# A change to a kernel

A Trainium2 kernel in Tile. Each change is traced through the code before it is run; then its result is given, and at the end why.

## The kernel

This version passes the check below.

~~~python
from contextlib import ExitStack
import concourse.bass as bass
import concourse.tile as tile
from concourse import mybir
from concourse.masks import make_identity
from concourse._compat import with_exitstack
FP = mybir.dt.float32
AF = mybir.ActivationFunctionType
ALU = mybir.AluOpType
AX = mybir.AxisListType
P = 128
N = 64
D = 512
K = D // P
H = 8
TT = 2
T = TT * P
EPS = 1e-5
@with_exitstack
def kernel_body(ctx: ExitStack, tc: tile.TileContext, a: dict, out: bass.AP):
    nc = tc.nc
    x_d, adj_d, adjT_d = a["x"], a["adj"], a["adjT"]
    n_tok = x_d.shape[0]
    n_blk = n_tok // T
    const = ctx.enter_context(tc.tile_pool(name="const", bufs=1))
    wpool = ctx.enter_context(tc.tile_pool(name="weights", bufs=1))
    big = ctx.enter_context(tc.tile_pool(name="big", bufs=2))
    med = ctx.enter_context(tc.tile_pool(name="med", bufs=3))
    small = ctx.enter_context(tc.tile_pool(name="small", bufs=4))
    ps_tr = ctx.enter_context(tc.tile_pool(name="ps_tr", bufs=2, space=bass.MemoryType.PSUM))
    ps_mm = ctx.enter_context(tc.tile_pool(name="ps_mm", bufs=3, space=bass.MemoryType.PSUM))
    ps_sc = ctx.enter_context(tc.tile_pool(name="ps_sc", bufs=2, space=bass.MemoryType.PSUM))
    ps_sm = ctx.enter_context(tc.tile_pool(name="ps_sm", bufs=1, space=bass.MemoryType.PSUM))
    def load(b: int):
        x = big.tile([P, TT, D], FP, tag="x", name=f"x_{b}", bufs=3)
        nc.sync.dma_start(x, x_d[b * T : (b + 1) * T, :].rearrange("(t p) d -> p t d", p=P))
        adj = med.tile([P, TT, N], FP, tag="adj", name=f"adj_{b}")
        nc.sync.dma_start(adj, adj_d[b * T : (b + 1) * T, :].rearrange("(t p) j -> p t j", p=P))
        adjT = med.tile([P, TT, N], FP, tag="adjT", name=f"adjT_{b}")
        nc.sync.dma_start(adjT, adjT_d[b * T : (b + 1) * T, :].rearrange("(t p) j -> p t j", p=P))
        return x, adj, adjT
    first = load(0)
    def weight(name: str, cols: int, engine):
        w = wpool.tile([P, K, cols], FP, tag=name, name=name)
        engine.dma_start(w, a[name].rearrange("(k p) o -> p k o", p=P))
        return w
    def column(name: str):
        c = const.tile([P, K], FP, tag=name, name=name)
        nc.scalar.dma_start(c, a[name])
        return c
    def row(name: str):
        r = const.tile([P, D], FP, tag=name, name=name)
        nc.scalar.dma_start(r, a[name].to_broadcast([P, D]))
        return r
    places = {"q": "L3_Wk2", "k": "L2_Wo", "qT": "L3_Wk0", "kT": "L3_Wk1"}
    def factor(ap, which: str, layer: int):
        w = wpool.tile([P, K, D], FP, tag=places[which], name=f"{which}_{layer}")
        nc.scalar.dma_start(w, ap.rearrange("(k p) o -> p k o", p=P))
        return w
    f0 = [factor(a["L0_Wqk"][:, i * D : (i + 1) * D], c, 0) for i, c in enumerate("qk")]
    w0v = weight("L0_Wv", D, nc.scalar)
    mcol = const.tile([P, n_tok // P], FP, tag="mcol", name="mcol")
    nc.scalar.dma_start(mcol, a["maskcol"])
    b1q, b1k, b1v = column("L1_bq"), column("L1_bk"), row("L1_bv")
    w1v = weight("L1_Wv", D, nc.scalar)
    b2q, b2k, b2v, b2o = column("L2_bq"), column("L2_bk"), row("L2_bv"), row("L2_bo")
    w2q, w2k, w2v = (weight(f"L2_W{c}", D, nc.scalar) for c in "qkv")
    ident = const.tile([P, P], FP, tag="ident", name="ident")
    make_identity(nc, ident)
    ones_bd = const.tile([P, P], FP, tag="ones_bd", name="ones_bd")
    nc.gpsimd.memset(ones_bd, 0.0)
    eye = const.tile([P, N], FP, tag="eye", name="eye")
    for g in range(2):
        h = slice(g * N, (g + 1) * N)
        nc.vector.memset(ones_bd[h, h], 1.0)
        nc.vector.tensor_copy(eye[h, :], ident[h, h])
    neghalf = const.tile([P, TT], FP, tag="neghalf", name="neghalf")
    nc.gpsimd.memset(neghalf, -0.5)
    msc = const.tile([P, n_tok // P], FP, tag="msc", name="msc")
    nc.vector.tensor_scalar(msc, mcol, float(D) ** -0.5, None, ALU.mult)
    n_bd = 4
    bds = []
    for i in range(n_bd):
        e = const.tile([P, TT, P], FP, tag=f"bd{i}", name=f"bd{i}")
        nc.gpsimd.memset(e, 0.0)
        bds.append(e)
    pbds = []
    for i in range(2):
        e = const.tile([P, TT, H // 2, P], FP, tag=f"pbd{i}", name=f"pbd{i}")
        nc.gpsimd.memset(e, 0.0)
        pbds.append(e)
    turn = [0]
    def next_bd():
        turn[0] += 1
        return bds[turn[0] % n_bd]
    def norm_T(x, name: str):
        stats = small.tile([P, TT, 6], FP, tag="stats", name=f"stats_{name}")
        mv = small.tile([P, TT, 2], FP, tag="mv", name=f"mv_{name}")
        for t in range(TT):
            nc.vector.bn_stats(stats[:, t, :], x[:, t, :])
            nc.vector.bn_aggr(mv[:, t, :], stats[:, t, :])
        ve = small.tile([P, TT], FP, tag="ve", name=f"ve_{name}")
        nc.vector.tensor_scalar(ve, mv[:, :, 1], EPS, None, ALU.add)
        rstd = small.tile([P, TT], FP, tag="rstd", name=f"rstd_{name}")
        nc.gpsimd.tensor_tensor(rstd, ve, neghalf, ALU.pow)
        nmr = small.tile([P, TT], FP, tag="nmr", name=f"nmr_{name}")
        nc.vector.scalar_tensor_tensor(nmr, mv[:, :, 0], -1.0, rstd, ALU.mult, ALU.mult)
        hT = big.tile([P, K, T], FP, tag="hT", name=f"hT_{name}")
        hs = []
        for t in range(TT):
            h = med.tile([P, D], FP, tag="h", name=f"h_{name}_{t}", bufs=6)
            hs.append(h)
            nc.scalar.activation(
                h, x[:, t, :], AF.Relu, bias=nmr[:, t : t + 1], scale=rstd[:, t : t + 1]
            )
            pt = ps_tr.tile([P, K, P], FP, tag="tr", name=f"tr_{name}_{t}")
            for k in range(K):
                nc.tensor.transpose(pt[:, k, :], h[:, k * P : (k + 1) * P], ident)
            nc.vector.tensor_copy(hT[:, :, t * P : (t + 1) * P], pt)
        return hs, hT
    def project_T(hT, w, col0: int, bias, tag: str, name: str):
        y = big.tile([P, K, T], FP, tag=tag, name=f"{tag}_{name}")
        per = D // T
        for m0 in range(0, K, per):
            pm = ps_mm.tile([P, per, T], FP, tag="mm", name=f"pm_{tag}_{name}_{m0}")
            for i in range(per):
                c = col0 + (m0 + i) * P
                for k in range(K):
                    nc.tensor.matmul(
                        pm[:, i, :], w[:, k, c : c + P], hT[:, k, :],
                        start=(k == 0), stop=(k == K - 1),
                    )
            ys = y[:, m0 : m0 + per, :]
            if bias is None:
                nc.scalar.copy(ys, pm)
            else:
                for i in range(per):
                    nc.scalar.activation(
                        ys[:, i, :], pm[:, i, :], AF.Identity,
                        bias=bias[:, m0 + i : m0 + i + 1],
                    )
        return y
    def project(hT, w, t: int, name: str, stop: bool = True):
        pm = ps_mm.tile([P, D], FP, tag="mm", name=f"pm_{name}_{t}")
        for k in range(K):
            nc.tensor.matmul(
                pm, hT[:, k, t * P : (t + 1) * P], w[:, k, :],
                start=(k == 0), stop=stop and k == K - 1,
            )
        return pm
    def products(uT, vT, name: str):
        ps = ps_sc.tile([P, TT, N], FP, tag="sc", name=f"sc_{name}")
        for t in range(TT):
            for g in range(2):
                c = slice(t * P + g * N, t * P + (g + 1) * N)
                for k in range(K):
                    nc.tensor.matmul(
                        ps[g * N : (g + 1) * N, t, :], uT[:, k, c], vT[:, k, c],
                        start=(k == 0), stop=(k == K - 1),
                    )
        return ps
    def graph_sums(e, cols: int, name: str):
        ps = ps_sm.tile([P, cols], FP, tag="sm", name=f"sm_{name}")
        nc.tensor.matmul(ps, ones_bd, e, start=True, stop=True)
        return ps
    def normalised_bd(e, eps: float, name: str):
        den = graph_sums(e.rearrange("p t i -> p (t i)"), TT * N, name)
        r = small.tile([P, TT, N], FP, tag="r", name=f"r_{name}", bufs=2)
        rf = r.rearrange("p t i -> p (t i)")
        if eps:
            nc.vector.tensor_scalar(rf, den, eps, None, ALU.add)
            nc.vector.reciprocal(rf, rf)
        else:
            nc.vector.reciprocal(rf, den)
        bd = next_bd()
        for g in range(2):
            h = slice(g * N, (g + 1) * N)
            nc.vector.tensor_tensor(bd[h, :, h], e[h], r[h], ALU.mult)
        return bd
    def transposed(w, which: str, layer: int):
        wT = wpool.tile([P, K, D], FP, tag=places[f"{which}T"], name=f"{which}T_{layer}")
        for m in range(K):
            pt = ps_tr.tile([P, K, P], FP, tag="tr", name=f"tw_{which}{layer}_{m}")
            for k in range(K):
                nc.tensor.transpose(pt[:, k, :], w[:, k, m * P : (m + 1) * P], ident)
            nc.vector.tensor_copy(wT[:, m, :], pt.rearrange("p k i -> p (k i)"))
        return wT
    def folded(aT, bT, layer: int):
        m = wpool.tile([P, K, D], FP, tag=f"fold{layer}", name=f"fold{layer}")
        for i in range(K):
            pm = ps_mm.tile([P, D], FP, tag="mm", name=f"pf_{layer}_{i}")
            for k in range(K):
                nc.tensor.matmul(
                    pm, aT[:, k, i * P : (i + 1) * P], bT[:, k, :],
                    start=(k == 0), stop=(k == K - 1),
                )
            nc.scalar.copy(m[:, i, :], pm)
        return m
    made0, made1 = [], []
    def setup0():
        qT, kT = (transposed(w, c, 0) for w, c in zip(f0, "qk"))
        return (folded(qT, kT, 0),)
    def setup1():
        qT, kT = (transposed(factor(a[f"L1_W{c}"], c, 1), c, 1) for c in "qk")
        m = folded(kT, qT, 1)
        pu = ps_sm.tile([P, K], FP, tag="sm", name="pu1")
        for i in range(K):
            for k in range(K):
                nc.tensor.matmul(
                    pu[:, i : i + 1], qT[:, k, i * P : (i + 1) * P], b1k[:, k : k + 1],
                    start=(k == 0), stop=(k == K - 1),
                )
        u = const.tile([P, K], FP, tag="u1", name="u1")
        nc.vector.tensor_copy(u, pu)
        bqr = med.tile([P, K, P], FP, tag="pT", name="bqr", bufs=2)
        nc.vector.tensor_copy(bqr, b1q.unsqueeze(2).to_broadcast([P, K, P]))
        pc = ps_mm.tile([P, D], FP, tag="mm", name="pc1")
        for k in range(K):
            nc.tensor.matmul(pc, bqr[:, k, :], kT[:, k, :], start=(k == 0), stop=(k == K - 1))
        c = const.tile([P, D], FP, tag="c1", name="c1")
        nc.scalar.copy(c, pc)
        pd = ps_sm.tile([P, 1], FP, tag="sm", name="pd1")
        for k in range(K):
            nc.tensor.matmul(
                pd, bqr[:, k, :], b1k[:, k : k + 1], start=(k == 0), stop=(k == K - 1)
            )
        d = const.tile([P, 1], FP, tag="d1", name="d1")
        nc.vector.tensor_copy(d, pd)
        return m, u, c, d, weight("L2_Wo", D, nc.scalar), [
            weight(f"L3_Wk{i}", D, nc.scalar) for i in range(3)
        ]
    def layer0(b: int, x, adjT):
        hs, hT = norm_T(x, f"0_{b}")
        if not made0:
            made0.extend(setup0())
        (m0,) = made0
        bd = next_bd()
        for g in range(2):
            h = slice(g * N, (g + 1) * N)
            nc.gpsimd.tensor_tensor(
                bd[h, :, h],
                adjT[h],
                mcol[h, b * TT : (b + 1) * TT].unsqueeze(2).to_broadcast([N, TT, N]),
                ALU.mult,
            )
        w = small.tile([P, TT], FP, tag="w", name=f"w_{b}")
        for t in range(TT):
            pa = ps_mm.tile([P, D], FP, tag="mm", name=f"pa_{b}_{t}")
            nc.tensor.matmul(pa, bd[:, t, :], hs[t], start=True, stop=True)
            agg = med.tile([P, D], FP, tag="agg", name=f"agg_{b}_{t}", bufs=2)
            nc.scalar.copy(agg, pa)
            pg = project(hT, m0, t, f"g0_{b}")
            nc.vector.scalar_tensor_tensor(
                agg, pg, msc[:, b * TT + t : b * TT + t + 1], agg, ALU.mult, ALU.mult,
                accum_out=w[:, t : t + 1],
            )
        wd = small.tile([P, TT, N], FP, tag="e", name=f"wd_{b}")
        nc.vector.tensor_tensor(
            wd,
            eye.unsqueeze(1).to_broadcast([P, TT, N]),
            w.unsqueeze(2).to_broadcast([P, TT, N]),
            ALU.mult,
        )
        wrow = graph_sums(wd.rearrange("p t i -> p (t i)"), TT * N, f"w_{b}")
        mx = small.tile([P, TT], FP, tag="mx0", name=f"mx0_{b}")
        nc.vector.tensor_reduce(
            mx, wrow.rearrange("p (t i) -> p t i", t=TT), AX.X, ALU.max
        )
        nc.vector.tensor_tensor(w, w, mx, ALU.subtract)
        ex = small.tile([P, TT], FP, tag="ex", name=f"ex_{b}")
        nc.scalar.activation(ex, w, AF.Exp)
        tot = graph_sums(ex, TT, f"t_{b}")
        att = small.tile([P, TT], FP, tag="att", name=f"att_{b}")
        nc.vector.reciprocal(att, tot)
        nc.vector.tensor_tensor(att, att, ex, ALU.mult)
        for t in range(TT):
            pv = project(hT, w0v, t, f"v0_{b}")
            nc.vector.scalar_tensor_tensor(
                x[:, t, :], pv, att[:, t : t + 1], x[:, t, :], ALU.mult, ALU.add
            )
    def values(hT, w, bias, name: str):
        v = big.tile([P, TT, D], FP, tag="v", name=f"v_{name}")
        for t in range(TT):
            pv = project(hT, w, t, f"v_{name}")
            nc.vector.tensor_tensor(v[:, t, :], pv, bias, ALU.add)
        return v
    def layer1(b: int, x, adjT):
        hs, hT = norm_T(x, f"1_{b}")
        if not made1:
            made1.extend(setup1())
        m1, u1, c1, d1 = made1[:4]
        gT = project_T(hT, m1, 0, u1, "qT", f"1_{b}")
        be = small.tile([P, TT], FP, tag="be", name=f"be_{b}")
        for t in range(TT):
            hc = med.tile([P, D], FP, tag="agg", name=f"hc_{b}_{t}", bufs=2)
            nc.vector.scalar_tensor_tensor(
                hc, hs[t], 1.0, c1, ALU.mult, ALU.mult, accum_out=be[:, t : t + 1]
            )
        nc.vector.tensor_scalar(be, be, d1, None, ALU.add)
        s = products(gT, hT, f"1_{b}")
        v = values(hT, w1v, b1v, f"1_{b}")
        e = small.tile([P, TT, N], FP, tag="e", name=f"e1_{b}")
        for t in range(TT):
            nc.scalar.activation(e[:, t, :], s[:, t, :], AF.Exp, bias=be[:, t : t + 1])
        nc.vector.tensor_tensor(e, e, adjT, ALU.mult)
        bd = normalised_bd(e, 0.0, f"1_{b}")
        for t in range(TT):
            po = ps_mm.tile([P, D], FP, tag="mm", name=f"po1_{b}_{t}")
            nc.tensor.matmul(po, bd[:, t, :], v[:, t, :], start=True, stop=True)
            nc.vector.tensor_tensor(x[:, t, :], po, x[:, t, :], ALU.add)
    def layer2(b: int, x, adj):
        hq = H // 2
        _, hT = norm_T(x, f"2_{b}")
        qT = project_T(hT, w2q, 0, b2q, "qT", f"2_{b}")
        kT = project_T(hT, w2k, 0, b2k, "kT", f"2_{b}")
        ss = [
            ps_sc.tile([P, TT, hq, N], FP, tag="sc", name=f"s2_{b}_{par}") for par in range(2)
        ]
        for t in range(TT):
            for c in range(hq):
                for g in range(2):
                    tok = slice(t * P + g * N, t * P + (g + 1) * N)
                    for par in range(2):
                        f = slice(par * N, (par + 1) * N)
                        nc.tensor.matmul(
                            ss[par][g * N : (g + 1) * N, t, c, :],
                            qT[f, c, tok], kT[f, c, tok],
                            start=True, stop=True,
                        )
        v = values(hT, w2v, b2v, f"2_{b}")
        for t in range(TT):
            nc.gpsimd.tensor_tensor(x[:, t, :], x[:, t, :], b2o, ALU.add)
        for par in range(2):
            e = med.tile([P, TT, hq, N], FP, tag="e2", name=f"e2_{b}_{par}", bufs=2)
            nc.vector.tensor_tensor(
                e, ss[par], adj.unsqueeze(2).to_broadcast([P, TT, hq, N]), ALU.mult
            )
            mx = small.tile([P, TT, hq], FP, tag="mx2", name=f"mx2_{b}_{par}")
            nc.vector.tensor_reduce(mx, e, AX.X, ALU.max)
            nc.vector.tensor_tensor(
                e, e, mx.unsqueeze(3).to_broadcast([P, TT, hq, N]), ALU.subtract
            )
            nc.scalar.activation(e, e, AF.Exp, scale=0.25)
            r = small.tile([P, TT, hq], FP, tag="r2", name=f"r2_{b}_{par}")
            nc.vector.tensor_reduce(r, e, AX.X, ALU.add)
            nc.vector.reciprocal(r, r)
            for g in range(2):
                h = slice(g * N, (g + 1) * N)
                nc.gpsimd.tensor_tensor(
                    pbds[par][h, :, :, h],
                    e[h],
                    r[h].unsqueeze(3).to_broadcast([N, TT, hq, N]),
                    ALU.mult,
                )
        w2o = made1[4]
        cT = big.tile([P, K, T], FP, tag="hT", name=f"cT_{b}")
        for t in range(TT):
            pc = ps_mm.tile([P, hq, P], FP, tag="mm", name=f"pc_{b}_{t}")
            for par in range(2):
                pt = ps_tr.tile([P, hq, P], FP, tag="tr", name=f"tr2_{b}_{t}_{par}")
                for c in range(hq):
                    nc.tensor.transpose(pt[:, c, :], pbds[par][:, t, c, :], ident)
                pT = med.tile([P, hq, P], FP, tag="pT", name=f"pT_{b}_{t}_{par}", bufs=2)
                nc.scalar.copy(pT, pt)
                for c in range(hq):
                    f = (2 * c + par) * N
                    nc.tensor.matmul(
                        pc[par * N : (par + 1) * N, c, :],
                        v[:, t, f : f + N], pT[:, c, :],
                        start=True, stop=True,
                    )
            nc.scalar.copy(cT[:, :, t * P : (t + 1) * P], pc)
        for t in range(TT):
            po = project(cT, w2o, t, f"o2_{b}")
            nc.vector.tensor_tensor(x[:, t, :], po, x[:, t, :], ALU.add)
    def setup3():
        aw = const.tile([P, K, 2], FP, tag="aw", name="aw")
        nc.sync.dma_start(aw, a["L3_aw"])
        bv = const.tile([P, K], FP, tag="bv3", name="bv3")
        nc.sync.dma_start(bv, a["L3_bv"])
        ab = const.tile([P, 1], FP, tag="ab", name="ab")
        nc.sync.dma_start(ab, a["L3_ab"].to_broadcast([P, 1]))
        halves = []
        for i in range(2):
            w = big.tile([P, K // 2, D], FP, tag="v", name=f"w3vT_{i}")
            nc.sync.dma_start(
                w,
                a["L3_WvT"][i * D // 2 : (i + 1) * D // 2, :].rearrange("(k p) o -> p k o", p=P),
            )
            halves.append(w)
        pu = ps_sm.tile([P, K, 2], FP, tag="sm", name="pu")
        for m in range(K):
            for k in range(K):
                nc.tensor.matmul(
                    pu[:, m, :],
                    halves[k // 2][:, k % 2, m * P : (m + 1) * P],
                    aw[:, k, :],
                    start=(k == 0), stop=(k == K - 1),
                )
        u = const.tile([P, K, 2], FP, tag="u", name="u")
        nc.vector.tensor_copy(u, pu)
        ui = const.tile([P, K, P], FP, tag="ui", name="ui")
        nc.vector.tensor_copy(ui, u[:, :, 1:2].to_broadcast([P, K, P]))
        bvr = med.tile([P, K, P], FP, tag="pT", name="bvr", bufs=2)
        nc.vector.tensor_copy(bvr, bv.unsqueeze(2).to_broadcast([P, K, P]))
        pc = ps_sm.tile([P, 2], FP, tag="sm", name="pc3")
        for k in range(K):
            nc.tensor.matmul(pc, bvr[:, k, :], aw[:, k, :], start=(k == 0), stop=(k == K - 1))
        cc = small.tile([P, 2], FP, tag="cc", name="cc", bufs=1)
        nc.vector.tensor_copy(cc, pc)
        c3 = const.tile([P, 1], FP, tag="c3", name="c3")
        nc.vector.tensor_tensor(c3, cc[:, 0:1], cc[:, 1:2], ALU.add)
        nc.vector.tensor_tensor(c3, c3, ab, ALU.add)
        bs = const.tile([P, D], FP, tag="bs", name="bs")
        nc.sync.dma_start(bs, a["L3_bk"][0:1, :].to_broadcast([P, D]))
        for i in range(1, 3):
            bi = med.tile([P, D], FP, tag="agg", name=f"bk{i}", bufs=2)
            nc.sync.dma_start(bi, a["L3_bk"][i : i + 1, :].to_broadcast([P, D]))
            nc.gpsimd.tensor_tensor(bs, bs, bi, ALU.add)
        return u, ui, c3, bs
    made3 = []
    def layer3(b: int, x, adjT):
        _, hT = norm_T(x, f"3_{b}")
        if not made3:
            made3.extend(setup3())
        u, ui, c3, bs = made3
        w3 = made1[5]
        pj = ps_sm.tile([P, TT], FP, tag="sm", name=f"pj_{b}")
        for t in range(TT):
            for k in range(K):
                nc.tensor.matmul(
                    pj[:, t : t + 1], hT[:, k, t * P : (t + 1) * P], u[:, k, 0:1],
                    start=(k == 0), stop=(k == K - 1),
                )
        sj = small.tile([P, TT], FP, tag="sj", name=f"sj_{b}")
        nc.vector.tensor_scalar(sj, pj, c3, None, ALU.add)
        pi = ps_sc.tile([P, TT, P], FP, tag="sc", name=f"pi_{b}")
        for k in range(K):
            nc.tensor.matmul(
                pi.rearrange("p t i -> p (t i)"), ui[:, k, :], hT[:, k, :],
                start=(k == 0), stop=(k == K - 1),
            )
        z = small.tile([P, TT, N], FP, tag="e", name=f"z_{b}")
        for g in range(2):
            h = slice(g * N, (g + 1) * N)
            nc.vector.tensor_tensor(
                z[h], pi[h, :, h], sj[h].unsqueeze(2).to_broadcast([N, TT, N]), ALU.add
            )
        e = small.tile([P, TT, N], FP, tag="e", name=f"e3_{b}")
        nc.vector.scalar_tensor_tensor(e, z, 0.2, z, ALU.mult, ALU.max)
        nc.scalar.activation(e, e, AF.Exp)
        nc.vector.tensor_tensor(e, e, adjT, ALU.mult)
        bd = normalised_bd(e, 1e-12, f"3_{b}")
        y = [None] * TT
        for i in (2, 1, 0):
            for t in range(TT):
                pm = project(hT, w3[i], t, f"y{i}_{b}", stop=(i == 2))
                if i < 2:
                    nc.tensor.matmul(pm, bd[:, t, :], y[t], start=False, stop=True)
                y[t] = med.tile([P, D], FP, tag="y", name=f"y{i}_{b}_{t}", bufs=4)
                if i:
                    nc.scalar.copy(y[t], pm)
                else:
                    nc.vector.tensor_tensor(y[t], pm, bs, ALU.add)
        for t in range(TT):
            nc.vector.scalar_tensor_tensor(
                x[:, t, :], y[t], 0.0, x[:, t, :], ALU.max, ALU.add
            )
        nc.sync.dma_start(out[b * T : (b + 1) * T, :].rearrange("(t p) d -> p t d", p=P), x)
    for b0 in range(0, n_blk, 2):
        pair = [(b, first if b == 0 else load(b)) for b in (b0, b0 + 1)]
        for b, (x, adj, adjT) in pair:
            layer0(b, x, adjT)
        for b, (x, adj, adjT) in pair:
            layer1(b, x, adjT)
        for b, (x, adj, adjT) in pair:
            layer2(b, x, adj)
        for b, (x, adj, adjT) in pair:
            layer3(b, x, adjT)
def _laid_out(i):
    def column(b):
        return b.reshape(K, P).T
    x = i["x"]
    g, n, d = x.shape
    return {
        "x": x.reshape(g * n, d),
        "adj": i["adj"].reshape(g * n, n),
        "adjT": i["adj"].transpose(0, 2, 1).reshape(g * n, n),
        "nodemask": i["nodemask"],
        "maskcol": i["nodemask"].reshape(g * n // P, P).T,
        "L0_Wqk": i["L0_gnn_Wqk"],
        "L0_Wv": i["L0_gnn_Wv"],
        "L1_Wq": i["L1_gnn_Wq_w"].T,
        "L1_Wk": i["L1_gnn_Wk_w"].T,
        "L1_Wv": i["L1_gnn_Wv_w"].T,
        "L1_bq": column(i["L1_gnn_Wq_b"]),
        "L1_bk": column(i["L1_gnn_Wk_b"]),
        "L1_bv": i["L1_gnn_Wv_b"].reshape(1, D),
        "L2_Wq": i["L2_gnn_Wq"].T,
        "L2_Wk": i["L2_gnn_Wk"].T,
        "L2_Wv": i["L2_gnn_Wv"].T,
        "L2_Wo": i["L2_gnn_Wo"].T,
        "L2_bq": column(i["L2_gnn_bq"]),
        "L2_bk": column(i["L2_gnn_bk"]),
        "L2_bv": i["L2_gnn_bv"].reshape(1, D),
        "L2_bo": i["L2_gnn_bo"].reshape(1, D),
        "L3_WvT": i["L3_gnn_Wv"].T,
        "L3_bv": column(i["L3_gnn_bv"]),
        "L3_aw": i["L3_gnn_aw"].reshape(2, K, P).transpose(2, 1, 0),
        "L3_ab": i["L3_gnn_ab"].reshape(1, 1),
        "L3_Wk0": i["L3_gnn_Wk"][0],
        "L3_Wk1": i["L3_gnn_Wk"][1],
        "L3_Wk2": i["L3_gnn_Wk"][2],
        "L3_bk": i["L3_gnn_bk"],
    }
def kernel(**inputs):
    import numpy as _np
    import concourse.bacc as _bacc
    import concourse.tile as _tile
    from concourse import mybir as _mybir
    from concourse.bass_utils import run_bass_kernel_spmd as _run
    nc = _bacc.Bacc("TRN2", target_bir_lowering=False, num_devices=1)
    arrays, args = {}, {}
    for name, v in _laid_out({k: _np.asarray(v) for k, v in inputs.items()}).items():
        v = _np.ascontiguousarray(v)
        arrays[f"in_{name}_dram"] = v
        args[name] = nc.dram_tensor(
            f"in_{name}_dram", v.shape, _mybir.dt.from_np(v.dtype), kind="ExternalInput"
        ).ap()
    shape = inputs["x"].shape
    out = nc.dram_tensor("out_0_dram", (shape[0] * shape[1], shape[2]), FP, kind="ExternalOutput").ap()
    with _tile.TileContext(nc) as tc:
        kernel_body(tc, args, out)
    r = _run(nc, [arrays], core_ids=[0])
    return r.results[0]["out_0_dram"].reshape(shape)
~~~

## The check

Each version is built for the chip and then run in the instruction-level simulator with its race detector on. The run must end, and the outputs must be finite and agree with the reference within bounds. A version can fail by a data race, a semaphore race, a deadlock, NaN or inf, wrong values, a read of memory that it has not written, or a refusal by the build. The simulator fills memory that was never written with NaN and refuses most reads of bytes that still belong to an earlier tile. Tile gives a tile its slot at its first write; tiles of one tag take their slots in the order in which the code first writes them, while other ready work may be reordered; a deadlock over slots is found when the kernel is built.

## Change 1, to the kernel above

~~~diff
--- before.py
+++ after.py
@@ -26,19 +26,21 @@
     wpool = ctx.enter_context(tc.tile_pool(name="weights", bufs=1))
     big = ctx.enter_context(tc.tile_pool(name="big", bufs=2))
     med = ctx.enter_context(tc.tile_pool(name="med", bufs=3))
-    small = ctx.enter_context(tc.tile_pool(name="small", bufs=4))
+    small = ctx.enter_context(tc.tile_pool(name="small", bufs=3))
     ps_tr = ctx.enter_context(tc.tile_pool(name="ps_tr", bufs=2, space=bass.MemoryType.PSUM))
     ps_mm = ctx.enter_context(tc.tile_pool(name="ps_mm", bufs=3, space=bass.MemoryType.PSUM))
-    ps_sc = ctx.enter_context(tc.tile_pool(name="ps_sc", bufs=2, space=bass.MemoryType.PSUM))
+    ps_sc = ctx.enter_context(tc.tile_pool(name="ps_sc", bufs=1, space=bass.MemoryType.PSUM))
     ps_sm = ctx.enter_context(tc.tile_pool(name="ps_sm", bufs=1, space=bass.MemoryType.PSUM))
     def load(b: int):
         x = big.tile([P, TT, D], FP, tag="x", name=f"x_{b}", bufs=3)
         nc.sync.dma_start(x, x_d[b * T : (b + 1) * T, :].rearrange("(t p) d -> p t d", p=P))
-        adj = med.tile([P, TT, N], FP, tag="adj", name=f"adj_{b}")
-        nc.sync.dma_start(adj, adj_d[b * T : (b + 1) * T, :].rearrange("(t p) j -> p t j", p=P))
+        adjq = med.tile([P, TT, 2, N], FP, tag="adjq", name=f"adjq_{b}")
+        aq = adj_d[b * T : (b + 1) * T, :].rearrange("(t g q) j -> q t g j", g=2, q=N)
+        for g in range(2):
+            nc.sync.dma_start(adjq[g * N : (g + 1) * N], aq)
         adjT = med.tile([P, TT, N], FP, tag="adjT", name=f"adjT_{b}")
         nc.sync.dma_start(adjT, adjT_d[b * T : (b + 1) * T, :].rearrange("(t p) j -> p t j", p=P))
-        return x, adj, adjT
+        return x, adjq, adjT
     first = load(0)
     def weight(name: str, cols: int, engine):
         w = wpool.tile([P, K, cols], FP, tag=name, name=name)
@@ -84,11 +86,6 @@
         e = const.tile([P, TT, P], FP, tag=f"bd{i}", name=f"bd{i}")
         nc.gpsimd.memset(e, 0.0)
         bds.append(e)
-    pbds = []
-    for i in range(2):
-        e = const.tile([P, TT, H // 2, P], FP, tag=f"pbd{i}", name=f"pbd{i}")
-        nc.gpsimd.memset(e, 0.0)
-        pbds.append(e)
     turn = [0]
     def next_bd():
         turn[0] += 1
@@ -212,7 +209,7 @@
                 )
         u = const.tile([P, K], FP, tag="u1", name="u1")
         nc.vector.tensor_copy(u, pu)
-        bqr = med.tile([P, K, P], FP, tag="pT", name="bqr", bufs=2)
+        bqr = med.tile([P, K, P], FP, tag="pT", name="bqr", bufs=3)
         nc.vector.tensor_copy(bqr, b1q.unsqueeze(2).to_broadcast([P, K, P]))
         pc = ps_mm.tile([P, D], FP, tag="mm", name="pc1")
         for k in range(K):
@@ -308,14 +305,12 @@
             po = ps_mm.tile([P, D], FP, tag="mm", name=f"po1_{b}_{t}")
             nc.tensor.matmul(po, bd[:, t, :], v[:, t, :], start=True, stop=True)
             nc.vector.tensor_tensor(x[:, t, :], po, x[:, t, :], ALU.add)
-    def layer2(b: int, x, adj):
+    def layer2(b: int, x, adjq):
         hq = H // 2
         _, hT = norm_T(x, f"2_{b}")
         qT = project_T(hT, w2q, 0, b2q, "qT", f"2_{b}")
         kT = project_T(hT, w2k, 0, b2k, "kT", f"2_{b}")
-        ss = [
-            ps_sc.tile([P, TT, hq, N], FP, tag="sc", name=f"s2_{b}_{par}") for par in range(2)
-        ]
+        ss = ps_sc.tile([P, TT, hq, 2, N], FP, tag="sc", name=f"s2_{b}")
         for t in range(TT):
             for c in range(hq):
                 for g in range(2):
@@ -323,53 +318,55 @@
                     for par in range(2):
                         f = slice(par * N, (par + 1) * N)
                         nc.tensor.matmul(
-                            ss[par][g * N : (g + 1) * N, t, c, :],
-                            qT[f, c, tok], kT[f, c, tok],
+                            ss[f, t, c, g, :], qT[f, c, tok], kT[f, c, tok],
                             start=True, stop=True,
                         )
         v = values(hT, w2v, b2v, f"2_{b}")
         for t in range(TT):
             nc.gpsimd.tensor_tensor(x[:, t, :], x[:, t, :], b2o, ALU.add)
-        for par in range(2):
-            e = med.tile([P, TT, hq, N], FP, tag="e2", name=f"e2_{b}_{par}", bufs=2)
+        pTs = []
+        for t in range(TT):
+            e = med.tile([P, hq, 2, N], FP, tag="e2", name=f"e2_{b}_{t}", bufs=3)
             nc.vector.tensor_tensor(
-                e, ss[par], adj.unsqueeze(2).to_broadcast([P, TT, hq, N]), ALU.mult
-            )
-            mx = small.tile([P, TT, hq], FP, tag="mx2", name=f"mx2_{b}_{par}")
+                e, ss[:, t], adjq[:, t].unsqueeze(1).to_broadcast([P, hq, 2, N]), ALU.mult
+            )
+            mx = small.tile([P, hq, 2], FP, tag="mx2", name=f"mx2_{b}_{t}")
             nc.vector.tensor_reduce(mx, e, AX.X, ALU.max)
             nc.vector.tensor_tensor(
-                e, e, mx.unsqueeze(3).to_broadcast([P, TT, hq, N]), ALU.subtract
+                e, e, mx.unsqueeze(3).to_broadcast([P, hq, 2, N]), ALU.subtract
             )
             nc.scalar.activation(e, e, AF.Exp, scale=0.25)
-            r = small.tile([P, TT, hq], FP, tag="r2", name=f"r2_{b}_{par}")
+            r = small.tile([P, hq, 2], FP, tag="r2", name=f"r2_{b}_{t}")
             nc.vector.tensor_reduce(r, e, AX.X, ALU.add)
             nc.vector.reciprocal(r, r)
-            for g in range(2):
-                h = slice(g * N, (g + 1) * N)
-                nc.gpsimd.tensor_tensor(
-                    pbds[par][h, :, :, h],
-                    e[h],
-                    r[h].unsqueeze(3).to_broadcast([N, TT, hq, N]),
-                    ALU.mult,
+            nc.gpsimd.tensor_tensor(
+                e, e, r.unsqueeze(3).to_broadcast([P, hq, 2, N]), ALU.mult
+            )
+            pt = ps_tr.tile([P, hq, P], FP, tag="tr", name=f"tr2_{b}_{t}")
+            for c in range(hq):
+                nc.tensor.transpose(
+                    pt[:, c, :], e[:, c].rearrange("p g j -> p (g j)"), ident
                 )
+            pT = med.tile([P, hq, P], FP, tag="pT", name=f"pT_{b}_{t}", bufs=3)
+            nc.scalar.copy(pT, pt)
+            pTs.append(pT)
+        pcs = ps_sc.tile([P, 2, hq, TT, N], FP, tag="sc", name=f"pc_{b}")
+        for t in range(TT):
+            for c in range(hq):
+                for par in range(2):
+                    f = (2 * c + par) * N
+                    for g in range(2):
+                        h = slice(g * N, (g + 1) * N)
+                        nc.tensor.matmul(
+                            pcs[par * N : (par + 1) * N, g, c, t, :],
+                            v[h, t, f : f + N], pTs[t][h, c, par * N : (par + 1) * N],
+                            start=True, stop=True,
+                        )
+        cT = big.tile([P, K, T], FP, tag="hT", name=f"cT_{b}")
+        cg = cT.rearrange("p c (t g q) -> p c t g q", t=TT, g=2)
+        for g in range(2):
+            nc.scalar.copy(cg[:, :, :, g, :], pcs[:, g])
         w2o = made1[4]
-        cT = big.tile([P, K, T], FP, tag="hT", name=f"cT_{b}")
-        for t in range(TT):
-            pc = ps_mm.tile([P, hq, P], FP, tag="mm", name=f"pc_{b}_{t}")
-            for par in range(2):
-                pt = ps_tr.tile([P, hq, P], FP, tag="tr", name=f"tr2_{b}_{t}_{par}")
-                for c in range(hq):
-                    nc.tensor.transpose(pt[:, c, :], pbds[par][:, t, c, :], ident)
-                pT = med.tile([P, hq, P], FP, tag="pT", name=f"pT_{b}_{t}_{par}", bufs=2)
-                nc.scalar.copy(pT, pt)
-                for c in range(hq):
-                    f = (2 * c + par) * N
-                    nc.tensor.matmul(
-                        pc[par * N : (par + 1) * N, c, :],
-                        v[:, t, f : f + N], pT[:, c, :],
-                        start=True, stop=True,
-                    )
-            nc.scalar.copy(cT[:, :, t * P : (t + 1) * P], pc)
         for t in range(TT):
             po = project(cT, w2o, t, f"o2_{b}")
             nc.vector.tensor_tensor(x[:, t, :], po, x[:, t, :], ALU.add)
@@ -388,20 +385,20 @@
                 a["L3_WvT"][i * D // 2 : (i + 1) * D // 2, :].rearrange("(k p) o -> p k o", p=P),
             )
             halves.append(w)
-        pu = ps_sm.tile([P, K, 2], FP, tag="sm", name="pu")
-        for m in range(K):
+        us = []
+        for s in range(2):
+            awr = med.tile([P, K, P], FP, tag="pT", name=f"awr{s}", bufs=3)
+            nc.vector.tensor_copy(awr, aw[:, :, s : s + 1].to_broadcast([P, K, P]))
+            pu = ps_sc.tile([P, D], FP, tag="sc", name=f"pu{s}")
             for k in range(K):
                 nc.tensor.matmul(
-                    pu[:, m, :],
-                    halves[k // 2][:, k % 2, m * P : (m + 1) * P],
-                    aw[:, k, :],
+                    pu, awr[:, k, :], halves[k // 2][:, k % 2, :],
                     start=(k == 0), stop=(k == K - 1),
                 )
-        u = const.tile([P, K, 2], FP, tag="u", name="u")
-        nc.vector.tensor_copy(u, pu)
-        ui = const.tile([P, K, P], FP, tag="ui", name="ui")
-        nc.vector.tensor_copy(ui, u[:, :, 1:2].to_broadcast([P, K, P]))
-        bvr = med.tile([P, K, P], FP, tag="pT", name="bvr", bufs=2)
+            u = const.tile([P, D], FP, tag=f"u{s}", name=f"u{s}")
+            nc.scalar.copy(u, pu)
+            us.append(u)
+        bvr = med.tile([P, K, P], FP, tag="pT", name="bvr", bufs=3)
         nc.vector.tensor_copy(bvr, bv.unsqueeze(2).to_broadcast([P, K, P]))
         pc = ps_sm.tile([P, 2], FP, tag="sm", name="pc3")
         for k in range(K):
@@ -417,36 +414,40 @@
             bi = med.tile([P, D], FP, tag="agg", name=f"bk{i}", bufs=2)
             nc.sync.dma_start(bi, a["L3_bk"][i : i + 1, :].to_broadcast([P, D]))
             nc.gpsimd.tensor_tensor(bs, bs, bi, ALU.add)
-        return u, ui, c3, bs
+        return us, c3, bs
     made3 = []
     def layer3(b: int, x, adjT):
-        _, hT = norm_T(x, f"3_{b}")
+        hs, hT = norm_T(x, f"3_{b}")
         if not made3:
             made3.extend(setup3())
-        u, ui, c3, bs = made3
+        us, c3, bs = made3
         w3 = made1[5]
-        pj = ps_sm.tile([P, TT], FP, tag="sm", name=f"pj_{b}")
-        for t in range(TT):
-            for k in range(K):
-                nc.tensor.matmul(
-                    pj[:, t : t + 1], hT[:, k, t * P : (t + 1) * P], u[:, k, 0:1],
-                    start=(k == 0), stop=(k == K - 1),
+        sij = small.tile([P, 2, TT], FP, tag="sij", name=f"sij_{b}")
+        for s in (1, 0):
+            for t in range(TT):
+                hu = med.tile([P, D], FP, tag="agg", name=f"hu_{b}_{s}_{t}", bufs=2)
+                nc.vector.scalar_tensor_tensor(
+                    hu, hs[t], 1.0, us[s], ALU.mult, ALU.mult,
+                    accum_out=sij[:, s, t : t + 1],
                 )
+        di = small.tile([P, TT, N], FP, tag="e", name=f"di_{b}")
+        nc.vector.tensor_tensor(
+            di,
+            eye.unsqueeze(1).to_broadcast([P, TT, N]),
+            sij[:, 1, :].unsqueeze(2).to_broadcast([P, TT, N]),
+            ALU.mult,
+        )
+        pi = graph_sums(di.rearrange("p t i -> p (t i)"), TT * N, f"i_{b}")
         sj = small.tile([P, TT], FP, tag="sj", name=f"sj_{b}")
-        nc.vector.tensor_scalar(sj, pj, c3, None, ALU.add)
-        pi = ps_sc.tile([P, TT, P], FP, tag="sc", name=f"pi_{b}")
-        for k in range(K):
-            nc.tensor.matmul(
-                pi.rearrange("p t i -> p (t i)"), ui[:, k, :], hT[:, k, :],
-                start=(k == 0), stop=(k == K - 1),
-            )
-        z = small.tile([P, TT, N], FP, tag="e", name=f"z_{b}")
-        for g in range(2):
-            h = slice(g * N, (g + 1) * N)
-            nc.vector.tensor_tensor(
-                z[h], pi[h, :, h], sj[h].unsqueeze(2).to_broadcast([N, TT, N]), ALU.add
-            )
-        e = small.tile([P, TT, N], FP, tag="e", name=f"e3_{b}")
+        nc.vector.tensor_scalar(sj, sij[:, 0, :], c3, None, ALU.add)
+        z = di
+        nc.vector.tensor_tensor(
+            z,
+            pi.rearrange("p (t i) -> p t i", t=TT),
+            sj.unsqueeze(2).to_broadcast([P, TT, N]),
+            ALU.add,
+        )
+        e = z
         nc.vector.scalar_tensor_tensor(e, z, 0.2, z, ALU.mult, ALU.max)
         nc.scalar.activation(e, e, AF.Exp)
         nc.vector.tensor_tensor(e, e, adjT, ALU.mult)
@@ -469,13 +470,13 @@
         nc.sync.dma_start(out[b * T : (b + 1) * T, :].rearrange("(t p) d -> p t d", p=P), x)
     for b0 in range(0, n_blk, 2):
         pair = [(b, first if b == 0 else load(b)) for b in (b0, b0 + 1)]
-        for b, (x, adj, adjT) in pair:
+        for b, (x, adjq, adjT) in pair:
             layer0(b, x, adjT)
-        for b, (x, adj, adjT) in pair:
+        for b, (x, adjq, adjT) in pair:
             layer1(b, x, adjT)
-        for b, (x, adj, adjT) in pair:
-            layer2(b, x, adj)
-        for b, (x, adj, adjT) in pair:
+        for b, (x, adjq, adjT) in pair:
+            layer2(b, x, adjq)
+        for b, (x, adjq, adjT) in pair:
             layer3(b, x, adjT)
 def _laid_out(i):
     def column(b):
~~~

### Trace

**1. The hunks, in order.**
- Pools: `small` goes from 4 to 3 slots, `ps_sc` from 2 to 1.
- `load`: `adj` becomes `adjq` `[P, TT, 2, N]`, filled by two DMAs.
- The two `pbds` constants and their memsets go.
- `bqr`: tag `pT` goes to three slots.
- `layer2` scores: one `ss` `[P, TT, hq, 2, N]` in tag `sc`, with rows set by `par`.
- `layer2` softmax: one pass per `t`, `e2` and `pT` at three slots, and a transpose of `e` itself.
- `layer2` output: `pcs` in tag `sc`, K=64 matmuls, two copies into `cT`.
- `setup3`: `awr{s}` (tag `pT`), `pu{s}` (tag `sc`), and `const` tiles with tag and name `u{s}`. `u` and `ui` go.
- `layer3`: `hs` dotted with `us[s]` into `sij`, a diagonal `di`, `graph_sums`, and in-place `z` and `e`.
- The main loop renames `adj`.

**2. PSUM space.** `ss` holds 2·4·2·64 = 1024 fp32, which is 4096 bytes or two banks. `pcs` has the same size. The sum is `ps_tr` 2 + `ps_mm` 3 + `ps_sc` 1·2 + `ps_sm` 1 = 8 banks. Exactly eight exist, so it fits.

**3. SBUF space.** Per partition, `pbds` frees 2·4096 = 8192 bytes. Added are `adjq` 3072−1536 = 1536, `pT` 2048, `e2` 2048, and `u0` plus `ui`'s replacement about 2048. The `small` pool loses a slot per tag that does not set its own `bufs`. The total does not grow.

**4. Does `adjq` match `ss`?** The source row is b·256 + t·128 + g·64 + q, and `aq` orders it as q, t, g, j. Both partition halves receive it, so `adjq[par*64+q, t, g, j]` is the adjacency of query q in graph g. `ss[f, t, c, g, :]` takes `qT[f, c, tok]` as the stationary operand: output partition par·64+q, column j. With `unsqueeze(1)` to `[P, hq, 2, N]` the product agrees. Only `ss` comes from PSUM.

**5. Do the score matmuls collide in a bank?** Bank t holds c, g, j = 512 fp32. `par=0` uses array rows 0–63 and writes partitions 0–63. `par=1` uses rows 64–127 and writes partitions 64–127. The row tiles differ and the bank is the same, but the quadrants differ. The Trainium skill's PSUM page quotes a vendor warning against different row tiles in one bank at the same time, while its measured collision is for one bank × quadrant. This is a real residual doubt, not a shown failure. Every matmul is a lone `start=True, stop=True`, so cleared bits lose no partial sum.

**6. Output path of layer 2.** The transpose of `e[:, c]`, whose columns are (g j), gives `pT[g*64+j, c, par*64+q]`. The matmul contracts `v[h, t, f:f+N]` over j in graph g, with f=(2c+par)·64. It writes `pcs[par*64+d, g, c, t, q]`. Here g is both the row tile and the bank: offset g·512 fp32. The copy `cg[:, :, :, g, :]` from `pcs[:, g]` has shape [P, c, t, q] on both sides, and token t·128+g·64+q is correct. The zero blocks of `pbds` are not needed, because cross-graph terms are never contracted.

**7. Can the single `sc` slot cycle?** For b=0, `ss` is read by two VectorE multiplies, whose results lead to the transposes, and then `pcs` is first written. `pcs` is freed by two ScalarE copies before `s2_1`. In `layer1`, `sc_1_0` is freed by its exponentials before `sc_1_1`. No holder of the slot waits on its successor.

**8. `pT`, `e2`, `small`.** `pTs` keeps two tiles, `pT_b_0` and `pT_b_1`, in three slots. `e2` dies at its transposes. In `small`, `di` is alone in tag `e` during its use, and `ex`, `w`, `rstd` each have one holder at a time per block. Three slots suffice.

**9. Values in `setup3` and `layer3`.** `pu` has identical rows: Σ over k of aw[k, s]·WvT[k, o]. `sij[:, s, t]` is the dot product of a token with it, as before. `eye` times `sij[:, 1]` through `ones_bd` gives each row its graph's 64 scores. `z = di` overwrites after the sum has read it, since it needs `pi`. The arithmetic holds.

**10. Who else owns the new names?** The new line is `u = const.tile([P, D], FP, tag=f"u{s}", name=f"u{s}")`. For s=0 the tag is `u0`, unused elsewhere. For s=1 it is `u1`. `setup1` already has `u = const.tile([P, K], FP, tag="u1", name="u1")` in the same pool, and `const` has `bufs=1`. The two tiles therefore share one slot. The old code's tag `u` did not meet it.

**11. When is the old `u1` released?** It is kept in `made1` and read as the bias in `project_T(hT, m1, 0, u1, "qT", ...)` by every `layer1`. Its release depends on all its readers, the last block's included. Order for four blocks:
- b0=0: `layer1(0)` makes and reads it, and `layer1(1)` reads it. Then `layer3(0)` runs `setup3`, where `nc.scalar.copy(u, pu)` for s=1 is the first write of the second `u1`.
- b0=2: `layer1(2)` and `layer1(3)` still read the old `u1`.

So the copy waits for `layer1(3)`.

**12. Can reordering rescue it?** `layer1(3)` needs `x_3`. Tag `x` has three slots, held by `x_0`, `x_1`, `x_2`. `x_3` needs `x_0` freed, which follows the output DMA of `layer3(0)`. That layer reads `us[1]`, the new `u1`, in its first dot products. The loop closes: new `u1` → last reader of old `u1` → `x_3` → `x_0` → new `u1`. Also, `pu1` in the single `sc` slot is held by the waiting copy, while later `products` need that slot. No scheduling order breaks this.

**13. Does it depend on the size?** `n_blk = n_tok // T`, and the input shapes are not printed. With two blocks the old `u1` is dead before `setup3` and the sharing would be harmless, apart from the duplicate name. `x` has `bufs=3` and the main loop steps by pairs, which fits more than two blocks.

**14. Weighing.** The address mappings, bank count and other slots close. The diagonal row tiles of step 5 are only a possible fault. The shared tag `u1` gives a certain slot cycle for four or more blocks, met when the kernel is built. The forecast is a deadlock. The main chance of a pass is an input of only two blocks.

Verdict before the run: it deadlocks (chance of passing: 8 in 100).

### Result

The version deadlocked.

~~~text
DeadlockException: Deadlock detected!
Tile x_3_1384 (needed by I-1385, InstDMACopy from kernel.py::36) is waiting for a slot of tag 'x' of pool 'big' (bufs=3); all of that tag's slots are held by x_0_82, x_1_143, x_2_1377.
Tile adjT_3_1389 (needed by I-1390, InstDMACopy from kernel.py::42) is waiting for a slot of tag 'adjT' of pool 'med' (bufs=3); all of that tag's slots are held by adjT_0_87, adjT_1_148, adjT_2_1382.
Tile adjq_5_2382 (needed by I-2383, InstDMACopy from kernel.py::40) is waiting for a slot of tag 'adjq' of pool 'med' (bufs=3); all of that tag's slots are held by adjq_2_1379, adjq_3_1386, adjq_4_2375.
Tile u1_1176 (needed by I-1177, InstTensorCopy from kernel.py::399) is waiting for a slot of tag 'u1' (without tag= or offset=, a tile's tag is its name) of pool 'const' (bufs=1); all of that tag's slots are held by u1_506.
Tile pm_y0_0_1_1262 (needed by I-1263, InstMatmult from kernel.py::143) is waiting for a slot of tag 'mm' of pool 'ps_mm' (bufs=3); all of that tag's slots are held by pm_y0_0_0_1254, pm_y1_0_0_1238, pm_y1_0_1_1246.
Tile hT_0_2_1403 (needed by I-1411, InstTensorCopy from kernel.py::116) is waiting for a slot of tag 'hT' of pool 'big' (bufs=2); all of that tag's slots are held by hT_3_0_1133, hT_3_1_1285.
If the tiles on a line above must be live at the same time, raise bufs= for their tag or give some of them another tag.
  line 533, in kernel: with _tile.TileContext(nc) as tc:
~~~

## Trying a fix

Steps 10 to 12 found this fault. The message's `u1_1176` is the `[P, D]` tile of `setup3`, waiting on `u1_506` of `setup1` in `const` (`bufs=1`). `x_3_1384` waits behind `x_0_82`. The repair gives the new tiles tags of their own.

~~~diff
--- before.py
+++ after.py
@@ -396,5 +396,5 @@
                     start=(k == 0), stop=(k == K - 1),
                 )
-            u = const.tile([P, D], FP, tag=f"u{s}", name=f"u{s}")
+            u = const.tile([P, D], FP, tag=f"u3_{s}", name=f"u3_{s}")
             nc.scalar.copy(u, pu)
             us.append(u)
~~~

Tags `u3_0` and `u3_1` occur nowhere else, so the copy in `setup3` no longer waits for `layer1(3)`, and `x_0` can be released to `x_3`. The old `u1` now takes a slot of its own, only 16 bytes of data, and PSUM stays at eight banks. What remains is a fault that the deadlock hid: the two row tiles that write one bank of `ss`, in different quadrants, or a wrong value. Both look less likely than a pass. Chance of passing: 86 in 100.

The patched version passed the check.

The run confirms that separate tags end the standstill and that no second fault hid behind it in the check; the patched version was not run on a chip. The patch cures the fault for the check, adds no order and keeps every part of the change. It gives up only the shared slot: the `[P, K]` and `[P, D]` tiles now have one each. No other printed tag clashes in this way.

## Why change 1 failed

Tiles of one tag in one pool share its slots, and a slot passes on only after the last use of its holder. With `bufs=1` a later tile of the tag therefore waits for every use of the earlier one. Here those uses include the reads in `layer1(3)`, which needs `x_3`; `x_3` needs `layer3(0)` or `layer3(1)` to finish, and both read the tile that waits. The first part comes from Tile's slot rules, and the message shows both waits. Before the change the tags `u` and `ui` in `setup3` kept these tiles apart from the one of `setup1`.

On a chip. The build stops while the instructions are being ordered, so no program exists and nothing reaches a chip.

The trace in hindsight. The forecast of a deadlock was right, and by the real cause: steps 10, 11 and 12 hold. Step 12 follows only `x_0`; `x_1` is blocked in the same way, because `layer3(1)` also reads `us[1]`. Step 7 left `pu0` and `pu1` out of tag `sc`, and its last sentence is false for `pu1`: its copy waits for the `layer1` of all later blocks, and with six blocks `layer1(5)` is reached only after later tiles of `sc` have been used. Step 13 rested on an unprinted `n_blk`; the message settles it, since `adjq_5` exists and there are thus at least six blocks. The patched version keeps the row-tile matmuls of step 5 unchanged, and its simulator pass leaves that doubt about the chip open.

To carry over. When a change adds tiles with a computed tag such as `f"u{s}"` to a `bufs=1` pool, expand the tag for each index and compare it with every tag already in that pool. If one matches, check whether the older tile is still used by code after the new tile's first write, for example in later blocks.
